# First version of a raw-Bass gated cross-attention kernel: split-float32r matmuls, per-batch attention loop, memory projection, gate and RMS-norm phases

A Trainium2 kernel in raw Bass, reviewed for correctness before it was run.

## The reference

~~~python
import numpy as np
import jax
import jax.numpy as jnp
def _softmax(x, axis=-1):
    return jax.nn.softmax(x, axis=axis)
def _gelu(x):
    return jax.nn.gelu(x, approximate=True)
def _silu(x):
    return jax.nn.silu(x)
def _sigmoid(x):
    return jax.nn.sigmoid(x)
def _layernorm(x, axis=-1, eps=1e-05):
    m = jnp.mean(x, axis=axis, keepdims=True)
    v = jnp.var(x, axis=axis, keepdims=True)
    return (x - m) / jnp.sqrt(v + eps)
def _scatter_add(tgt, idx, src, axis=0):
    return tgt.at[idx].add(src)
def _segment_sum(src, seg, n):
    return jax.ops.segment_sum(src, seg, n)
kernel_name = 'mk_xattn_seq_d1_seqx_r2_aae670'
def setup_inputs(seed: int=0):
    np.random.seed(seed)
    _w = jnp.asarray
    def _rec_inputs():
        import jax
        import jax.numpy as jnp
        _rk = jax.random.key(seed)
        x = -0.000125 + 0.9999 * jax.random.normal(jax.random.fold_in(_rk, 1), (8, 100, 1024), jnp.float32)
        _lenS = 100 - jax.random.randint(jax.random.fold_in(_rk, 7), (8,), 0, max(1, 100 // 4) + 1, jnp.int32)
        _lenS2 = 722 - jax.random.randint(jax.random.fold_in(_rk, 8), (8,), 0, max(1, 722 // 4) + 1, jnp.int32)
        _ctx_1024P = jax.random.normal(jax.random.fold_in(_rk, 11), (8, 16, 512), jnp.float32)
        _ctx_1024c = jax.random.dirichlet(jax.random.fold_in(_rk, 511), 0.3 * jnp.ones((16,), jnp.float32), (8, 722))
        _ctx_1024t = jnp.einsum('bsk,bkd->bsd', _ctx_1024c, _ctx_1024P)
        _ctx_1024t = _ctx_1024t * jax.lax.rsqrt(jnp.mean(jnp.square(_ctx_1024t)) + 1e-12) * 0.953939
        ctx_1024 = 4.13588e-05 + 0.999923 * (_ctx_1024t + 0.3 * jax.random.normal(jax.random.fold_in(_rk, 611), (8, 722, 512), jnp.float32))
        return (x, ctx_1024)
    x, ctx_1024 = _rec_inputs()
    def _L0_xattn_setup():
        import jax, jax.numpy as jnp
        import numpy as np
        EPS = 1e-06
        def _rmsnorm(x, w):
            var = jnp.mean(jnp.square(x), axis=-1, keepdims=True)
            return x * jax.lax.rsqrt(var + EPS) * w
        key = jax.random.key(seed)
        ks = jax.random.split(key, 6)
        B, N, M = (4, 2048, 1024)
        d_model, memory_dim = (1024, 512)
        hidden_states = jax.random.normal(ks[0], (B, N, d_model), dtype=jnp.float32)
        memory = jax.random.normal(ks[1], (B, M, memory_dim), dtype=jnp.float32)
        W_mem = jax.random.normal(ks[2], (d_model, memory_dim), dtype=jnp.float32) / np.sqrt(memory_dim)
        W_gate = jax.random.normal(ks[3], (d_model, 2 * d_model), dtype=jnp.float32) / np.sqrt(2 * d_model)
        b_gate = jax.random.normal(ks[4], (d_model,), dtype=jnp.float32) * 0.01
        norm_w = jnp.ones((d_model,), dtype=jnp.float32)
        return {'hidden_states': hidden_states, 'memory': memory, 'W_mem': W_mem, 'W_gate': W_gate, 'b_gate': b_gate, 'norm_w': norm_w}
    _L0_xattn_all = _L0_xattn_setup()
    _L0_xattn_in = {k: v for k, v in _L0_xattn_all.items() if k in ('W_mem', 'W_gate', 'b_gate', 'norm_w')}
    del _L0_xattn_all
    return {'x': x, 'ctx_1024': ctx_1024, 'L0_xattn_W_mem': _L0_xattn_in['W_mem'], 'L0_xattn_W_gate': _L0_xattn_in['W_gate'], 'L0_xattn_b_gate': _L0_xattn_in['b_gate'], 'L0_xattn_norm_w': _L0_xattn_in['norm_w']}
def reference(x, ctx_1024, L0_xattn_W_mem, L0_xattn_W_gate, L0_xattn_b_gate, L0_xattn_norm_w):
    import jax
    import jax.numpy as jnp
    def _L0_xattn_ref(hidden_states, memory, W_mem, W_gate, b_gate, norm_w):
        import jax, jax.numpy as jnp
        import numpy as np
        EPS = 1e-06
        def _rmsnorm(x, w):
            var = jnp.mean(jnp.square(x), axis=-1, keepdims=True)
            return x * jax.lax.rsqrt(var + EPS) * w
        D = hidden_states.shape[-1]
        memory_proj = jnp.einsum('bme,de->bmd', memory, W_mem)
        scores = jnp.einsum('bnd,bmd->bnm', hidden_states, memory_proj) / jnp.sqrt(jnp.float32(D))
        attn = jax.nn.softmax(scores, axis=-1)
        memory_context = jnp.einsum('bnm,bmd->bnd', attn, memory_proj)
        gate_input = jnp.concatenate([hidden_states, memory_context], axis=-1)
        gate = jax.nn.sigmoid(jnp.einsum('bnf,df->bnd', gate_input, W_gate) + b_gate)
        fused = hidden_states + gate * memory_context
        return _rmsnorm(fused, norm_w)
    x = _L0_xattn_ref(x, ctx_1024, L0_xattn_W_mem, L0_xattn_W_gate, L0_xattn_b_gate, L0_xattn_norm_w)
    return x
_drawn_inputs = setup_inputs
def setup_inputs(seed=0):
    import zlib
    import numpy as np
    out = dict(_drawn_inputs(seed))
    spreads = {'L0_xattn_norm_w': (1.0, 0.2)}
    factors = {'L0_xattn_b_gate': 50.344}
    for name, (base, spread) in spreads.items():
        noise = np.random.default_rng([zlib.crc32(name.encode()), seed]).standard_normal(out[name].shape)
        drawn = base * np.exp(spread * noise) if base else spread * noise
        out[name] = jnp.asarray(drawn.astype(out[name].dtype))
    for name, factor in factors.items():
        out[name] = (out[name] * factor).astype(out[name].dtype)
    return out
~~~

## The kernel

A first version; none has passed the check yet.

The kernel computes gated cross-attention with RMS norm on transposed activations. It folds the memory projection into the query (`x @ W_mem`) and applies `W_mem` again only to the attended context. Every large matmul splits each operand into a float32r high part and a residual and sums three products, so the result stays close to fp32. The x half of the gate is computed inside the attention loop to keep TensorE busy, and each engine streams its own loop under explicit semaphores. Buffers of the later phases reuse the SBUF of the attention phase.

~~~python
from contextlib import ExitStack
import concourse.bass as bass
from concourse import mybir
B, N, D = 8, 100, 1024
M, C = 722, 512
P = 128
R = B * N
H = R // 2
KD, KC = D // P, C // P
MT = M // P
ML = M - MT * P
MH = M // 2
BANK = 512
WB = KD * P
EPS = 1e-6
J_MEM = 0
J_GX = J_MEM + KD // 2
J_MC = J_GX + KD
J_G2 = J_MC + KD // 2
STEPS = 2 * KD
def build(nc, xT, ctxT, ctxN, w_mem, w_gate_x, w_mem_t, w_gate_mc, b_gate, norm_w, outT):
    F32, F32R = mybir.dt.float32, mybir.dt.float32r
    ALU, ACT, AX = mybir.AluOpType, mybir.ActivationFunctionType, mybir.AxisListType
    top = ExitStack()
    with top:
        def sb(scope, name, shape, dt=F32):
            return scope.enter_context(nc.sbuf_tensor(name, shape, dt))
        def sem(name):
            return top.enter_context(nc.semaphore(name))
        act_hi = sb(top, "act_hi", [P, KD, R], F32R)
        act_lo = sb(top, "act_lo", [P, KD, R], F32R)
        q_hi = sb(top, "q_hi", [P, KC, R], F32R)
        q_lo = sb(top, "q_lo", [P, KC, R], F32R)
        acc = sb(top, "acc", [P, KD, R])
        w_stage = sb(top, "w_stage", [P, 2, WB])
        w_hi = [sb(top, f"w_hi{i}", [P, WB], F32R) for i in range(2)]
        w_lo = [sb(top, f"w_lo{i}", [P, WB], F32R) for i in range(2)]
        ident = sb(top, "ident", [N, N])
        bias_t = sb(top, "bias_t", [P, KD])
        norm_t = sb(top, "norm_t", [P, KD])
        eps_t = sb(top, "eps_t", [P, 1])
        top_score = sb(top, "top_score", [N, 1])
        neg_top = sb(top, "neg_top", [N, 1])
        row_sum = sb(top, "row_sum", [N, 1])
        row_inv = sb(top, "row_inv", [N, 1])
        with ExitStack() as attn:
            ct_stage = sb(attn, "ct_stage", [P, KC, M])
            cn_stage = sb(attn, "cn_stage", [P, MT + 1, C])
            ct_hi = sb(attn, "ct_hi", [P, KC, M], F32R)
            ct_lo = sb(attn, "ct_lo", [P, KC, M], F32R)
            cn_hi = sb(attn, "cn_hi", [P, MT + 1, C], F32R)
            cn_lo = sb(attn, "cn_lo", [P, MT + 1, C], F32R)
            qb_hi = sb(attn, "qb_hi", [P, KC, N], F32R)
            qb_lo = sb(attn, "qb_lo", [P, KC, N], F32R)
            probs = sb(attn, "probs", [N, M])
            pt_hi = sb(attn, "pt_hi", [P, MT + 1, N], F32R)
            pt_lo = sb(attn, "pt_lo", [P, MT + 1, N], F32R)
            pc = sb(attn, "pc", [N, C])
        mc = sb(top, "mc", [P, KD, R])
        x_again = sb(top, "x_again", [P, 2, H])
        gate = sb(top, "gate", [P, 2, H])
        square = sb(top, "square", [P, 2, H])
        square_sum = sb(top, "square_sum", [P, 2, H])
        rms_inv = sb(top, "rms_inv", [P, 2, H])
        mean_w = sb(top, "mean_w", [P, P])
        ps = top.enter_context(nc.psum_tensor("ps", [P, 8 * BANK], F32))
        def bank(i, cols, rows=P, at=0):
            return ps[0:rows, i * BANK + at:i * BANK + at + cols]
        scores = ps[0:N, 0:2 * (BANK + 1)].rearrange("p (h m) -> p h m", h=2)[:, :, 0:MH]
        GXB, PTB, PTB5, PCB = 2, 4, 5, 6
        G2B, MSB = 4, 6
        gx_ps = ps[:, GXB * BANK:(GXB + 2) * BANK].rearrange("p (h m) -> p h m", h=2)[:, :, 0:H]
        x_in = [sem(f"x_in{k}") for k in range(KD)]
        w_in = [sem(f"w_in{s}") for s in range(2)]
        ct_in = [sem(f"ct_in{s}") for s in range(2)]
        cn_in = [sem(f"cn_in{s}") for s in range(2)]
        const_in = sem("const_in")
        xa_in = [sem(f"xa_in{s}") for s in range(2)]
        stored = sem("stored")
        x_hi_done, x_lo_done = sem("x_hi_done"), sem("x_lo_done")
        w_hi_done, w_lo_done = sem("w_hi_done"), sem("w_lo_done")
        ct_hi_done, ct_lo_done = sem("ct_hi_done"), sem("ct_lo_done")
        cn_hi_done, cn_lo_done = sem("cn_hi_done"), sem("cn_lo_done")
        q_hi_done, q_lo_done = sem("q_hi_done"), sem("q_lo_done")
        pt_hi_done, pt_lo_done = sem("pt_hi_done"), sem("pt_lo_done")
        at_hi_done, at_lo_done = sem("at_hi_done"), sem("at_lo_done")
        mc_hi_done, mc_lo_done = sem("mc_hi_done"), sem("mc_lo_done")
        w_used = sem("w_used")
        q_made = sem("q_made")
        scores_made = sem("scores_made")
        probsT_made = sem("probsT_made")
        pc_made = sem("pc_made")
        pcT_made = sem("pcT_made")
        mc_made = sem("mc_made")
        gate_made = sem("gate_made")
        mean_made = sem("mean_made")
        consts_set = sem("consts_set")
        ident_zeroed = sem("ident_zeroed")
        qb_copied = sem("qb_copied")
        top_found, neg_top_set = sem("top_found"), sem("neg_top_set")
        exp_done = sem("exp_done")
        inv_set = sem("inv_set")
        pc_scaled = sem("pc_scaled")
        gx_saved = sem("gx_saved")
        mc_saved = sem("mc_saved")
        gate_summed = sem("gate_summed")
        gate_done = sem("gate_done")
        gated, fused = sem("gated"), sem("fused")
        squared, weighted = sem("squared"), sem("weighted")
        summed = sem("summed")
        root_done, inv_done = sem("root_done"), sem("inv_done")
        mean_w_set = sem("mean_w_set")
        out0_done, out1_done = sem("out0_done"), sem("out1_done")
        ct_rows = ctxT.rearrange("b c m -> (b c) m")
        cn_rows = ctxN.rearrange("b m c -> (b m) c")
        wgx_rows = w_gate_x.rearrange("t p n -> (t p) n")
        wg2_rows = w_gate_mc.rearrange("t p n -> (t p) n")
        block = top.enter_context(nc.Block())
        @block.sync
        def _(sp):
            def load_x(k):
                sp.dma_start(acc[:, k, :], xT[k * P:(k + 1) * P, :]).then_inc(x_in[k], 16)
            def load_w(j, src, slot):
                if not isinstance(j, int) or j >= 2:
                    sp.wait_ge(w_lo_done, j - 1)
                sp.dma_start(w_stage[:, slot, :], src).then_inc(w_in[slot], 16)
            def load_ctxT(b, first=False):
                for s in range(2):
                    if not first:
                        sp.wait_ge(ct_lo_done, 2 * b - 1 + s)
                    sp.dma_start(ct_stage[:, 2 * s:2 * s + 2, :],
                                 ct_rows[bass.ds(b * C + s * 2 * P, 2 * P), :]
                                 .rearrange("(k p) m -> p k m", p=P)).then_inc(ct_in[s], 16)
            def load_ctx(b, first=False):
                if not first:
                    sp.wait_ge(cn_lo_done, 2 * b - 1)
                sp.dma_start(cn_stage[:, 0:3, :], cn_rows[bass.ds(b * M, 3 * P), :]
                             .rearrange("(t p) c -> p t c", p=P)).then_inc(cn_in[0], 16)
                if not first:
                    sp.wait_ge(cn_lo_done, 2 * b)
                sp.dma_start(cn_stage[:, 3:MT, :], cn_rows[bass.ds(b * M + 3 * P, (MT - 3) * P), :]
                             .rearrange("(t p) c -> p t c", p=P)).then_inc(cn_in[1], 16)
                sp.dma_start(cn_stage[0:ML, MT, :],
                             cn_rows[bass.ds(b * M + MT * P, ML), :]).then_inc(cn_in[1], 16)
            load_x(0)
            load_w(0, w_mem[0], 0)
            load_x(1)
            load_x(2)
            load_w(1, w_mem[1], 1)
            load_x(3)
            load_x(4)
            load_x(5)
            load_w(2, w_mem[2], 0)
            load_x(6)
            load_x(7)
            load_w(3, w_mem[3], 1)
            load_ctxT(0, first=True)
            load_ctx(0, first=True)
            sp.dma_start(bias_t[:, :], b_gate).then_inc(const_in, 16)
            sp.dma_start(norm_t[:, :], norm_w).then_inc(const_in, 16)
            load_w(J_GX, w_gate_x[0], 0)
            load_w(J_GX + 1, w_gate_x[1], 1)
            def ahead(b, slot):
                load_w(J_GX + 2 + b, wgx_rows[bass.ds((b + 2) * P, P), :], slot)
                load_ctxT(b + 1)
                load_ctx(b + 1)
            with sp.Fori(0, B // 2 - 1) as i:
                b = 2 * i
                ahead(b, 0)
                ahead(b + 1, 1)
            load_w(J_MC, w_mem_t[0], 0)
            load_ctxT(B - 1)
            load_ctx(B - 1)
            load_w(J_MC + 1, w_mem_t[1], 1)
            load_w(J_MC + 2, w_mem_t[2], 0)
            load_w(J_MC + 3, w_mem_t[3], 1)
            load_w(J_G2, w_gate_mc[0], 0)
            def load_x_again(t, slot, half, tile, first=False):
                if not first:
                    sp.wait_ge(fused, t - 1)
                sp.dma_start(x_again[:, slot, :],
                             xT[bass.ds(tile * P, P), half * H:half * H + H]).then_inc(xa_in[slot], 16)
            sp.wait_ge(mc_made, 1)
            load_x_again(0, 0, 0, 0, first=True)
            load_x_again(1, 1, 0, 1, first=True)
            load_w(J_G2 + 1, w_gate_mc[1], 1)
            with sp.Fori(0, KD // 2 - 1) as i:
                t = 2 * i
                for u in range(2):
                    load_w(J_G2 + 2 + t + u, wg2_rows[bass.ds((t + u + 2) * P, P), :], u)
                    load_x_again(t + u + 2, u, 0, t + u + 2)
            with sp.Fori(0, KD // 2) as i:
                t = 2 * i
                for u in range(2):
                    load_w(J_G2 + KD + t + u, wg2_rows[bass.ds((t + u) * P, P), :], u)
                    load_x_again(t + u + KD, u, 1, t + u)
            out_v = outT.rearrange("(k p) r -> p k r", p=P)
            sp.wait_ge(out0_done, KD)
            sp.dma_start(out_v[:, :, 0:H], acc[:, :, 0:H]).then_inc(stored, 16)
            for k in range(KD):
                sp.wait_ge(out1_done, k + 1)
                sp.dma_start(out_v[:, k, H:R], acc[:, k, H:R]).then_inc(stored, 16)
            sp.wait_ge(stored, 16 * (KD + 1))
        @block.tensor
        def _(pe):
            def three(outs, weight, stream, first, last):
                (wh, wl), done = weight, None
                for wgt, part in ((wh, 0), (wh, 1), (wl, 0)):
                    for h, o in enumerate(outs):
                        done = nc.tensor.matmul(o, wgt, stream[h][part],
                                                start=first and wgt is wh and part == 0,
                                                stop=last and wgt is wl)
                return done
            def w_tile(slot, i):
                return w_hi[slot][:, i * P:(i + 1) * P], w_lo[slot][:, i * P:(i + 1) * P]
            def halves(hi, lo, k):
                return [(hi[:, k, h * H:(h + 1) * H], lo[:, k, h * H:(h + 1) * H]) for h in range(2)]
            for k in range(KD):
                if k % 2 == 0:
                    pe.wait_ge(w_lo_done, k // 2 + 1)
                pe.wait_ge(x_lo_done, k + 1)
                last_k = k == KD - 1
                if not last_k:
                    for c in range(KC):
                        done = three([bank(c, H), bank(c + 4, H)], w_tile(k // 2 % 2, k % 2 * 4 + c),
                                     halves(act_hi, act_lo, k), k == 0, False)
                else:
                    for h in range(2):
                        for c in range(KC):
                            done = three([bank(c + 4 * h, H)], w_tile(k // 2 % 2, k % 2 * 4 + c),
                                         halves(act_hi, act_lo, k)[h:h + 1], False, True)
                            if (h, c) != (1, KC - 1):
                                done.then_inc(q_made, 1)
                if k % 2 == 1:
                    done.then_inc(w_used, 1)
            def step(b, slot):
                pe.wait_ge(ct_lo_done, 2 * b + 2)
                pe.wait_ge(qb_copied, b + 1)
                for k in range(KC):
                    for lhs, rhs, part in ((qb_hi, ct_hi, 0), (qb_hi, ct_lo, 1), (qb_lo, ct_hi, 2)):
                        for h in range(2):
                            at = h * (MH - 1)
                            done = nc.tensor.matmul(bank(h, MH + 1, N), lhs[:, k, :],
                                                    rhs[:, k, at:at + MH + 1],
                                                    start=k == 0 and part == 0,
                                                    stop=k == KC - 1 and part == 2)
                done.then_inc(scores_made, 1)
                pe.wait_ge(w_lo_done, J_GX + 1 + b)
                pe.wait_ge(gx_saved, 2 * b + 2)
                def gate_x(k0, k1):
                    for k in range(k0, k1):
                        last = three([bank(GXB, H), bank(GXB + 1, H)], w_tile(slot, k),
                                     halves(act_hi, act_lo, k), k == 0, k == KD - 1)
                    return last
                gate_x(0, 4)
                pe.wait_ge(exp_done, b + 1)
                for t in range(MT + 1):
                    rows = P if t < MT else ML
                    o = bank(PTB, N, P, t * N) if t < MT else bank(PTB5, N, ML, KC * N)
                    done = nc.tensor.transpose(o, probs[:, t * P:t * P + rows], ident[:, :])
                done.then_inc(probsT_made, 1)
                gate_x(4, 6)
                pe.wait_ge(pt_lo_done, b + 1)
                pe.wait_ge(cn_lo_done, 2 * b + 2)
                for t in range(MT + 1):
                    rows = P if t < MT else ML
                    for lhs, rhs, part in ((pt_hi, cn_hi, 0), (pt_hi, cn_lo, 1), (pt_lo, cn_hi, 2)):
                        done = nc.tensor.matmul(bank(PCB, C, N), lhs[0:rows, t, :], rhs[0:rows, t, :],
                                                start=t == 0 and part == 0, stop=t == MT and part == 2)
                done.then_inc(pc_made, 1)
                gate_x(6, 8).then_inc(w_used, 1)
                pe.wait_ge(pc_scaled, b + 1)
                for c in range(KC):
                    done = nc.tensor.transpose(bank(PTB5, N, P, c * N), pc[:, c * P:(c + 1) * P],
                                               ident[:, :])
                done.then_inc(pcT_made, 1)
            pe.wait_ge(q_lo_done, 2 * KC)
            pe.wait_ge(consts_set, 1)
            with pe.Fori(0, B // 2) as i:
                b = 2 * i
                step(b, 0)
                step(b + 1, 1)
            pe.wait_ge(at_lo_done, B)
            pe.wait_ge(gx_saved, 2 * B + 2)
            def mc_block(q, slot, free):
                pe.wait_ge(w_lo_done, J_MC + 1 + q)
                for u in range(2):
                    if free:
                        pe.wait_ge(mc_lo_done, 2 * q + u - 1)
                        pe.wait_ge(mc_saved, 2 * q + u - 1)
                    for k in range(KC):
                        done = three([bank(2 * u, H), bank(2 * u + 1, H)], w_tile(slot, u * KC + k),
                                     halves(q_hi, q_lo, k), k == 0, k == KC - 1)
                    done.then_inc(mc_made, 1)
            mc_block(0, 0, False)
            mc_block(1, 1, True)
            mc_block(2, 0, True)
            mc_block(3, 1, True)
            def gate_mc(t, h, slot, free):
                pe.wait_ge(w_lo_done, J_G2 + 1 + t)
                if free:
                    pe.wait_ge(gate_summed, t - 1)
                for k in range(KD):
                    done = three([bank(G2B + slot, H)], w_tile(slot, k),
                                 halves(act_hi, act_lo, k)[h:h + 1], k == 0, k == KD - 1)
                done.then_inc(gate_made, 1)
            def mean_square(h):
                pe.wait_ge(summed, KD * (h + 1))
                nc.tensor.matmul(bank(MSB, H), mean_w[:, :], square_sum[:, h, :],
                                 start=True, stop=True).then_inc(mean_made, 1)
            pe.wait_ge(mc_lo_done, KD)
            gate_mc(0, 0, 0, False)
            gate_mc(1, 0, 1, False)
            with pe.Fori(1, KD // 2) as i:
                t = 2 * i
                gate_mc(t, 0, 0, True)
                gate_mc(t + 1, 0, 1, True)
            gate_mc(KD, 1, 0, True)
            gate_mc(KD + 1, 1, 1, True)
            mean_square(0)
            with pe.Fori(KD // 2 + 1, STEPS // 2) as i:
                t = 2 * i
                gate_mc(t, 1, 0, True)
                gate_mc(t + 1, 1, 1, True)
            mean_square(1)
        @block.scalar
        def _(act):
            def split_w(j, slot, free=None):
                act.wait_ge(w_in[slot], 8 * (j - slot) + 16)
                if free is not None:
                    act.wait_ge(*free)
                elif not isinstance(j, int) or j >= 2:
                    act.wait_ge(w_used, j - 1)
                nc.scalar.activation(w_hi[slot][:, :], w_stage[:, slot, :], ACT.Copy).then_inc(w_hi_done, 1)
            def split_x(k):
                act.wait_ge(x_in[k], 16)
                nc.scalar.activation(act_hi[:, k, :], acc[:, k, :], ACT.Copy).then_inc(x_hi_done, 1)
            def split_ctxT(b):
                if not isinstance(b, int) or b > 0:
                    act.wait_ge(scores_made, b)
                for s in range(2):
                    act.wait_ge(ct_in[s], 16 * b + 16)
                    nc.scalar.activation(ct_hi[:, 2 * s:2 * s + 2, :], ct_stage[:, 2 * s:2 * s + 2, :],
                                         ACT.Copy).then_inc(ct_hi_done, 1)
            def split_ctx(b):
                if not isinstance(b, int) or b > 0:
                    act.wait_ge(pc_made, b)
                act.wait_ge(cn_in[0], 16 * b + 16)
                nc.scalar.activation(cn_hi[:, 0:3, :], cn_stage[:, 0:3, :], ACT.Copy).then_inc(cn_hi_done, 1)
                act.wait_ge(cn_in[1], 32 * b + 32)
                nc.scalar.activation(cn_hi[:, 3:MT, :], cn_stage[:, 3:MT, :], ACT.Copy)
                nc.scalar.activation(cn_hi[0:ML, MT, :], cn_stage[0:ML, MT, :], ACT.Copy).then_inc(cn_hi_done, 1)
            split_x(0)
            split_w(0, 0)
            split_x(1)
            split_x(2)
            split_w(1, 1)
            split_x(3)
            split_x(4)
            split_w(2, 0)
            split_x(5)
            split_x(6)
            split_x(7)
            split_w(3, 1)
            split_ctxT(0)
            split_ctx(0)
            split_w(J_GX, 0)
            for h in range(2):
                for c in range(KC):
                    if (h, c) != (1, KC - 1):
                        act.wait_ge(q_made, h * KC + c + 1)
                    else:
                        act.wait_ge(w_used, KD // 2)
                    nc.scalar.activation(q_hi[:, c, h * H:(h + 1) * H], bank(c + 4 * h, H),
                                         ACT.Copy).then_inc(q_hi_done, 1)
            def step(b, slot, more):
                act.wait_ge(neg_top_set, b + 1)
                nc.scalar.activation(probs[:, :].rearrange("p (h m) -> p h m", h=2), scores, ACT.Exp,
                                     bias=neg_top[:, :], scale=float(D) ** -0.5,
                                     accum_out=row_sum[:, :]).then_inc(exp_done, 1)
                if more:
                    split_ctxT(b + 1)
                act.wait_ge(probsT_made, b + 1)
                nc.scalar.activation(pt_hi[:, 0:MT, :], bank(PTB, MT * N).rearrange("p (t n) -> p t n", n=N),
                                     ACT.Copy)
                nc.scalar.activation(pt_hi[0:ML, MT, :], bank(PTB5, N, ML, KC * N), ACT.Copy).then_inc(pt_hi_done, 1)
                split_w(J_GX + 1 + b, 1 - slot)
                act.wait_ge(pc_made, b + 1)
                act.wait_ge(inv_set, b + 1)
                nc.scalar.activation(pc[:, :], bank(PCB, C, N), ACT.Copy,
                                     scale=row_inv[:, :]).then_inc(pc_scaled, 1)
                if more:
                    split_ctx(b + 1)
                act.wait_ge(w_used, J_GX + 1 + b)
                nc.scalar.activation(acc[:, bass.ds(b, 1), 0:H].rearrange("p k r -> p (k r)"), bank(GXB, H),
                                     ACT.Copy).then_inc(gx_saved, 1)
                act.wait_ge(pcT_made, b + 1)
                nc.scalar.activation(q_hi[:, :, bass.ds(b * N, N)],
                                     bank(PTB5, KC * N).rearrange("p (c n) -> p c n", n=N),
                                     ACT.Copy).then_inc(at_hi_done, 1)
            with act.Fori(0, B // 2 - 1) as i:
                b = 2 * i
                step(b, 0, True)
                step(b + 1, 1, True)
            step(B - 2, 0, True)
            step(B - 1, 1, False)
            split_w(J_MC + 1, 1)
            def mc_tile(k, u):
                act.wait_ge(mc_made, k + 1)
                src = ps[:, 2 * u * BANK:(2 * u + 2) * BANK].rearrange("p (h m) -> p h m", h=2)[:, :, 0:H]
                nc.scalar.activation(act_hi[:, bass.ds(k, 1), :].rearrange("p k (h r) -> p (k h) r", h=2), src,
                                     ACT.Copy).then_inc(mc_hi_done, 1)
                nc.scalar.activation(mc[:, bass.ds(k, 1), :].rearrange("p k (h r) -> p (k h) r", h=2), src,
                                     ACT.Copy).then_inc(mc_saved, 1)
            def mc_pair(q, slot):
                mc_tile(2 * q, 0)
                mc_tile(2 * q + 1, 1)
                split_w(J_MC + 2 + q, slot, (mc_made, 2 * q + 2))
            with act.Fori(0, KD // 4) as i:
                q = 2 * i
                mc_pair(q, 0)
                mc_pair(q + 1, 1)
            act.wait_ge(const_in, 32)
            def gate_step(t, k, h, slot, more):
                if more:
                    split_w(J_G2 + 2 + t, slot, (gate_made, t + 1))
                act.wait_ge(gate_summed, t + 1)
                nc.scalar.activation(gate[:, slot, :], gate[:, slot, :], ACT.Sigmoid,
                                     bias=bias_t[:, bass.ds(k, 1)]).then_inc(gate_done, 1)
                act.wait_ge(fused, t + 1)
                if not isinstance(t, int) or t >= 2:
                    act.wait_ge(summed, t - 1)
                rows = acc[:, bass.ds(k, 1), h * H:(h + 1) * H].rearrange("p k r -> p (k r)")
                nc.scalar.activation(square[:, slot, :], rows, ACT.Square).then_inc(squared, 1)
                act.wait_ge(squared, t + 1)
                nc.scalar.activation(rows, rows, ACT.Copy, scale=norm_t[:, bass.ds(k, 1)]).then_inc(weighted, 1)
            def root(h):
                act.wait_ge(mean_made, h + 1)
                nc.scalar.activation(rms_inv[:, h, :], bank(MSB, H), ACT.Sqrt,
                                     bias=eps_t[:, :]).then_inc(root_done, 1)
            gate_step(0, 0, 0, 0, True)
            gate_step(1, 1, 0, 1, True)
            with act.Fori(1, KD // 2) as i:
                t = 2 * i
                gate_step(t, t, 0, 0, True)
                gate_step(t + 1, t + 1, 0, 1, True)
            gate_step(KD, 0, 1, 0, True)
            gate_step(KD + 1, 1, 1, 1, True)
            root(0)
            with act.Fori(KD // 2 + 1, STEPS // 2 - 1) as i:
                t = 2 * i
                gate_step(t, t - KD, 1, 0, True)
                gate_step(t + 1, t + 1 - KD, 1, 1, True)
            gate_step(STEPS - 2, KD - 2, 1, 0, False)
            gate_step(STEPS - 1, KD - 1, 1, 1, False)
            root(1)
        @block.vector
        def _(dve):
            def minus(out, whole, hi):
                return nc.vector.tensor_tensor(out, whole, hi.bitcast(F32), ALU.subtract)
            def split_w(j, slot):
                dve.wait_ge(w_hi_done, j + 1)
                minus(w_lo[slot][:, :], w_stage[:, slot, :], w_hi[slot][:, :]).then_inc(w_lo_done, 1)
            def split_x(k):
                dve.wait_ge(x_hi_done, k + 1)
                minus(act_lo[:, k, :], acc[:, k, :], act_hi[:, k, :]).then_inc(x_lo_done, 1)
            def split_ctxT(b):
                for s in range(2):
                    dve.wait_ge(ct_hi_done, 2 * b + s + 1)
                    minus(ct_lo[:, 2 * s:2 * s + 2, :], ct_stage[:, 2 * s:2 * s + 2, :],
                          ct_hi[:, 2 * s:2 * s + 2, :]).then_inc(ct_lo_done, 1)
            def split_ctx(b):
                dve.wait_ge(cn_hi_done, 2 * b + 1)
                minus(cn_lo[:, 0:3, :], cn_stage[:, 0:3, :], cn_hi[:, 0:3, :]).then_inc(cn_lo_done, 1)
                dve.wait_ge(cn_hi_done, 2 * b + 2)
                minus(cn_lo[:, 3:MT, :], cn_stage[:, 3:MT, :], cn_hi[:, 3:MT, :])
                minus(cn_lo[0:ML, MT, :], cn_stage[0:ML, MT, :], cn_hi[0:ML, MT, :]).then_inc(cn_lo_done, 1)
            split_x(0)
            split_w(0, 0)
            split_x(1)
            split_x(2)
            split_w(1, 1)
            split_x(3)
            split_x(4)
            split_w(2, 0)
            split_x(5)
            split_x(6)
            split_x(7)
            split_w(3, 1)
            split_ctxT(0)
            split_ctx(0)
            split_w(J_GX, 0)
            for h in range(2):
                for c in range(KC):
                    dve.wait_ge(q_hi_done, h * KC + c + 1)
                    done = minus(q_lo[:, c, h * H:(h + 1) * H], bank(c + 4 * h, H),
                                 q_hi[:, c, h * H:(h + 1) * H]).then_inc(q_lo_done, 1)
            dve.wait_ge(q_lo_done, 2 * KC)
            nc.vector.memset(eps_t[:, :], EPS).then_inc(gx_saved, 2)
            def step(b, slot, more):
                dve.wait_ge(scores_made, b + 1)
                nc.vector.reduce_max(top_score[:, :], scores, AX.XY).then_inc(top_found, 1)
                dve.wait_ge(top_found, b + 1)
                nc.vector.tensor_scalar(neg_top[:, :], top_score[:, :], -float(D) ** -0.5, None,
                                        ALU.mult).then_inc(neg_top_set, 1)
                if more:
                    split_ctxT(b + 1)
                dve.wait_ge(exp_done, b + 1)
                nc.vector.reciprocal(row_inv[:, :], row_sum[:, :]).then_inc(inv_set, 1)
                dve.wait_ge(pt_hi_done, b + 1)
                minus(pt_lo[:, 0:MT, :], bank(PTB, MT * N).rearrange("p (t n) -> p t n", n=N), pt_hi[:, 0:MT, :])
                minus(pt_lo[0:ML, MT, :], bank(PTB5, N, ML, KC * N), pt_hi[0:ML, MT, :]).then_inc(pt_lo_done, 1)
                split_w(J_GX + 1 + b, 1 - slot)
                dve.wait_ge(w_used, J_GX + 1 + b)
                nc.vector.tensor_copy(acc[:, bass.ds(b, 1), H:R].rearrange("p k r -> p (k r)"),
                                      bank(GXB + 1, H)).then_inc(gx_saved, 1)
                dve.wait_ge(at_hi_done, b + 1)
                minus(q_lo[:, :, bass.ds(b * N, N)], bank(PTB5, KC * N).rearrange("p (c n) -> p c n", n=N),
                      q_hi[:, :, bass.ds(b * N, N)]).then_inc(at_lo_done, 1)
                if more:
                    split_ctx(b + 1)
            with dve.Fori(0, B // 2 - 1) as i:
                b = 2 * i
                step(b, 0, True)
                step(b + 1, 1, True)
            step(B - 2, 0, True)
            step(B - 1, 1, False)
            split_w(J_MC + 1, 1)
            dve.wait_ge(mc_made, 1)
            nc.vector.memset(mean_w[:, :], 1.0 / D).then_inc(mean_w_set, 1)
            nc.vector.memset(square_sum[:, :, :], 0.0).then_inc(mean_w_set, 1)
            def mc_tile(k, u):
                dve.wait_ge(mc_hi_done, k + 1)
                src = ps[:, 2 * u * BANK:(2 * u + 2) * BANK].rearrange("p (h m) -> p h m", h=2)[:, :, 0:H]
                minus(act_lo[:, bass.ds(k, 1), :].rearrange("p k (h r) -> p (k h) r", h=2), src,
                      act_hi[:, bass.ds(k, 1), :].rearrange("p k (h r) -> p (k h) r", h=2)).then_inc(mc_lo_done, 1)
            def mc_pair(q, slot):
                mc_tile(2 * q, 0)
                mc_tile(2 * q + 1, 1)
                split_w(J_MC + 2 + q, slot)
            with dve.Fori(0, KD // 4) as i:
                q = 2 * i
                mc_pair(q, 0)
                mc_pair(q + 1, 1)
            dve.wait_ge(mc_saved, KD)
            dve.wait_ge(mean_w_set, 2)
            def gate_step(t, k, h, slot, more):
                rows = acc[:, bass.ds(k, 1), h * H:(h + 1) * H].rearrange("p k r -> p (k r)")
                mc_rows = mc[:, bass.ds(k, 1), h * H:(h + 1) * H].rearrange("p k r -> p (k r)")
                dve.wait_ge(gate_made, t + 1)
                nc.vector.tensor_tensor(gate[:, slot, :], bank(G2B + slot, H), rows, ALU.add).then_inc(gate_summed, 1)
                dve.wait_ge(gate_done, t + 1)
                nc.vector.tensor_tensor(gate[:, slot, :], gate[:, slot, :], mc_rows, ALU.mult).then_inc(gated, 1)
                dve.wait_ge(xa_in[slot], 8 * (t - slot) + 16)
                dve.wait_ge(gated, t + 1)
                nc.vector.tensor_tensor(rows, gate[:, slot, :], x_again[:, slot, :], ALU.add).then_inc(fused, 1)
                if more:
                    split_w(J_G2 + 2 + t, slot)
                dve.wait_ge(squared, t + 1)
                if not isinstance(t, int) or t > 0:
                    dve.wait_ge(summed, t)
                nc.vector.tensor_tensor(square_sum[:, h, :], square_sum[:, h, :], square[:, slot, :],
                                        ALU.add).then_inc(summed, 1)
            def invert(h):
                dve.wait_ge(root_done, h + 1)
                nc.vector.reciprocal(rms_inv[:, h, :], rms_inv[:, h, :]).then_inc(inv_done, 1)
            gate_step(0, 0, 0, 0, True)
            gate_step(1, 1, 0, 1, True)
            with dve.Fori(1, KD // 2) as i:
                t = 2 * i
                gate_step(t, t, 0, 0, True)
                gate_step(t + 1, t + 1, 0, 1, True)
            gate_step(KD, 0, 1, 0, True)
            gate_step(KD + 1, 1, 1, 1, True)
            invert(0)
            with dve.Fori(KD // 2 + 1, STEPS // 2 - 1) as i:
                t = 2 * i
                gate_step(t, t - KD, 1, 0, True)
                gate_step(t + 1, t + 1 - KD, 1, 1, True)
            gate_step(STEPS - 2, KD - 2, 1, 0, False)
            gate_step(STEPS - 1, KD - 1, 1, 1, False)
            invert(1)
            dve.wait_ge(weighted, STEPS)
            dve.wait_ge(inv_done, 2)
            for k in range(KD):
                nc.vector.tensor_tensor(acc[:, k, H:R], acc[:, k, H:R], rms_inv[:, 1, :],
                                        ALU.mult).then_inc(out1_done, 1)
        @block.gpsimd
        def _(pool):
            nc.gpsimd.memset(ident[:, :], 0.0).then_inc(ident_zeroed, 1)
            pool.wait_ge(ident_zeroed, 1)
            nc.gpsimd.affine_select(out=ident[:, :], in_=ident[:, :], compare_op=ALU.not_equal, fill=1.0,
                                    base=0, pattern=[[-1, N]], channel_multiplier=1).then_inc(consts_set, 1)
            def copy_q(b):
                nc.gpsimd.tensor_copy(qb_hi[:, :, :], q_hi[:, :, bass.ds(b * N, N)])
                nc.gpsimd.tensor_copy(qb_lo[:, :, :], q_lo[:, :, bass.ds(b * N, N)]).then_inc(qb_copied, 1)
            pool.wait_ge(q_lo_done, 2 * KC)
            copy_q(0)
            with pool.Fori(1, B) as b:
                pool.wait_ge(scores_made, b)
                copy_q(b)
            pool.wait_ge(inv_done, 1)
            pool.wait_ge(weighted, KD)
            for k in range(KD):
                nc.gpsimd.tensor_tensor(acc[:, k, 0:H], acc[:, k, 0:H], rms_inv[:, 0, :],
                                        ALU.mult).then_inc(out0_done, 1)
def kernel(x, ctx_1024, L0_xattn_W_mem, L0_xattn_W_gate, L0_xattn_b_gate, L0_xattn_norm_w):
    import numpy as np
    import concourse.bacc as bacc
    from concourse.bass_utils import run_bass_kernel_spmd
    x, ctx, wm, wg = (np.asarray(a) for a in (x, ctx_1024, L0_xattn_W_mem, L0_xattn_W_gate))
    wg = wg.reshape(KD, P, 2, KD, P).transpose(2, 0, 4, 3, 1)
    arrays = {
        "xT": x.reshape(R, D).T,
        "ctxT": ctx.transpose(0, 2, 1),
        "ctxN": ctx,
        "w_mem": wm.reshape(KD // 2, 2, P, C).transpose(0, 2, 1, 3).reshape(KD // 2, P, WB),
        "w_gate_x": wg[0].reshape(KD, P, WB),
        "w_mem_t": wm.reshape(KD // 2, 2, P, KC, P).transpose(0, 4, 1, 3, 2).reshape(KD // 2, P, WB),
        "w_gate_mc": wg[1].reshape(KD, P, WB),
        "b_gate": np.asarray(L0_xattn_b_gate).reshape(KD, P).T,
        "norm_w": np.asarray(L0_xattn_norm_w).reshape(KD, P).T,
    }
    arrays = {k: np.ascontiguousarray(v) for k, v in arrays.items()}
    nc = bacc.Bacc("TRN2", target_bir_lowering=False, num_devices=1)
    args = [nc.dram_tensor(k, v.shape, mybir.dt.from_np(v.dtype), kind="ExternalInput").ap()
            for k, v in arrays.items()]
    out = nc.dram_tensor("outT", (D, R), mybir.dt.float32, kind="ExternalOutput").ap()
    build(nc, *args, out)
    got = run_bass_kernel_spmd(nc, [arrays], core_ids=[0]).results[0]["outT"]
    return np.ascontiguousarray(got.T).reshape(B, N, D)
~~~

## The check

The check is the build for the chip, then a run in the instruction-level simulator with its race detector on. The run must end, and the outputs must be finite and agree with the reference within bounds. The ways it can end:

A. it passes
B. a data race: two accesses to the same memory (SBUF, PSUM or DRAM) that nothing orders, a PSUM bank conflict among them
C. a semaphore race: a wait that different increments can meet, or an increment or clear that is not ordered with a wait and can change what the wait sees
D. deadlock or hang: instructions wait on each other for ever, whether the build finds the cycle, the simulator stops, or the run times out
E. NaN or inf turns up in an output or on the way
F. wrong values: finite, but they differ from the reference by more than the check allows
G. a read of memory that was never written or still holds another tile's data, or an access out of bounds
H. the build refuses the kernel: no space, an operand or instruction that the hardware rules do not allow, or a check of the builder such as low-precision accumulation
I. the chip stops the program with an error

## The review, before the run

**SBUF space.** The long-lived tensors take about 127,460 bytes per partition and the `attn` scope 84,456. Together that is 211,916 of roughly 212,992 usable bytes, so it fits narrowly. The later tensors (42,112 bytes) lie over `ct_stage`, `cn_stage`, `ct_hi` and part of `ct_lo`. Their first writers wait on `mc_made`, directly or through a chain. PE raises `mc_made` after every scores and context matmul, so the reuse is ordered.

**Weight ring.** The 32 tiles are numbered 0 to 31.
- A load waits `w_lo_done >= j - 1`, so split j-2 has finished with `w_stage`.
- `w_in[slot]` is awaited at `8 * (j - slot) + 16`, which is 16 per use of the slot.
- `w_hi` is freed by `w_used >= j - 1`, then `(mc_made, 2 * q + 2)`, then `(gate_made, t + 1)`. Each matches the tile two back.

**Attention loop.**
- Scores banks 0 and 1: DVE's max precedes ACT's `Exp` through `neg_top_set`. PE passed `exp_done >= b` before it writes them again.
- Score columns: half 1 starts at rhs column 360 in PSUM column 512. The view with stride 513 therefore reads m = 361..721. The 362-column width is even.
- Bank 5 holds the last probability tile (columns 400..499) and the transposed context (0..399). PE's wait on `exp_done` covers the earlier `at_hi` and `at_lo` reads, because both precede that step's max and exp in engine order.
- Banks 2 and 3: ACT reads one and DVE the other. `gx_saved` starts at 2 and gains 2 per step. PE waits `2 * b + 2`, which needs both readers, and neither can run ahead because `w_used` gates them.
- `qb`, `probs`, `pt`, `pc`, `row_inv` and `neg_top` each have a wait before reuse.
- `q_hi` is overwritten only in slice b, after Pool copied that slice.

**Loads.** `ct_in` gains 16 per batch. `cn_in[1]` gets two DMAs and is awaited at `32 * b + 32`. Only 82 rows of the last tile are loaded, and only those are used.

**Gate phase.**
- `x_again` waits `fused >= t - 1`, and `square` waits `summed >= t - 1`.
- DVE waits on `gated` and `summed` before its own dependent reads.
- `mean_square` waits `summed` at 8 and 16.
- SP, ACT, DVE and PE advance in a consistent order, and no waiting cycle was found.
- Stores end at 16 * 9 = 144, which matches.

**Layouts and numerics.** The `w_mem`, `w_mem_t` and gate transposes give the right stationary operands. Softmax subtracts the scaled maximum. The three-product split keeps the error small. `accum_out` covers both halves.

**Builder risk.** `then_inc(gx_saved, 2)` on a compute instruction is unusual. So is merging a size-1 dynamic dimension with a sliced row in `"p k r -> p (k r)"`. Neither is clearly refused.

**Least trusted place: `mc_tile`.** ACT reads `src`, which is banks 2u and 2u+1 on all 128 partitions, into `act_hi` and raises `mc_hi_done`. It then reads the same `src` a second time into `mc` and raises `mc_saved`.

DVE waits only `dve.wait_ge(mc_hi_done, k + 1)` before its `minus` reads the same `src`. Its only wait on the second copy is `dve.wait_ge(mc_saved, KD)`, after the whole loop. PE's double wait on `mc_lo_done` and `mc_saved` protects the next write, but it does not separate the two readers.

For tile 0, ACT's second pass covers 800 elements per partition and starts as DVE is released, so the two passes overlap for most of their length. The same holds for all eight tiles.

The Trainium skill's PSUM page says that two engines touching one bank and quadrant at once collide, ScalarE read against VectorE read included. It says the readers mostly get wrong data. Every other bank shared by ACT and DVE has an ordered handoff, and this one has none.

A detector that counts only pairs with a write would let it through. One that holds banks exclusive will report it. Making DVE wait `mc_saved >= k + 1` would close it.

**Chances:** A 35%, B 47%, C 3%, D 3%, E 1%, F 3%, G 2%, H 5%, I 1%.

Forecast: B

## The result

The version failed with a data race.

~~~text
PsumBankConflict: PSUM bank conflict (core 0): DVE READ(ps) and the earlier Activation READ(ps) both use PSUM bank 0, partitions 0-31, and nothing orders them: the earlier instruction is Activation instruction #120 and engine DVE is only synchronized with Activation instructions through #119. Two engines may not access one 2048-byte PSUM bank within the same 32-partition quadrant at the same time, reads included and whether or not their bytes overlap (here partitions 0-127 on Activation and 0-127 on DVE): the bank is one single-ported RAM per partition and the hardware does not arbitrate. On trn2 the NEFF runs to completion and NRT reports TRAINIUM_NC_ERROR_TYPE_PSUM_COLLISION (NRT_EXEC_COMPLETED_WITH_ERR, code 1004), a colliding read can return corrupted data and a colliding Activation or DVE write is mostly dropped; measured for every pairing of a PE write, an Activation read or write and a DVE read or write in one block, clean across quadrants and across banks. Order the two with a semaphore wait, or put them on different banks. (neuron-cc's scheduler fences such pairs, in a pass concourse does not run; Tile serializes the accesses to each PSUM bank.)
Prior Instruction I-1479 : ACT Activation out=[dt.float32@mc_set:R[Activation_tmp_1477][[6400, 128], [1, 800]]] in=[dt.float32@ps_set:[[4096, 128], [512, 2], [1, 400]], 0, 1, 0] func=ActivationFunctionType.Copy  update:S[mc_saved]++1
Current Instruction I-1954 : DVE TensorTensor out=[dt.float32r@act_lo_set:R[DVE_tmp_1961][[6400, 128], [1, 800]]] in=[dt.float32@ps_set:[[4096, 128], [512, 2], [1, 400]], dt.float32@act_hi_set:R[DVE_tmp_1959][[6400, 128], [1, 800]]] op=AluOpType.subtract  update:S[mc_lo_done]++1
~~~

## The repair

A later version passed the same check. Against the failing version:

~~~diff
--- before.py
+++ after.py
@@ -84,7 +84,7 @@
         q_hi_done, q_lo_done = sem("q_hi_done"), sem("q_lo_done")
         pt_hi_done, pt_lo_done = sem("pt_hi_done"), sem("pt_lo_done")
         at_hi_done, at_lo_done = sem("at_hi_done"), sem("at_lo_done")
-        mc_hi_done, mc_lo_done = sem("mc_hi_done"), sem("mc_lo_done")
+        mc_lo_done = sem("mc_lo_done")
         w_used = sem("w_used")
         q_made = sem("q_made")
         scores_made = sem("scores_made")
@@ -286,7 +286,6 @@
                 pe.wait_ge(w_lo_done, J_MC + 1 + q)
                 for u in range(2):
                     if free:
-                        pe.wait_ge(mc_lo_done, 2 * q + u - 1)
                         pe.wait_ge(mc_saved, 2 * q + u - 1)
                     for k in range(KC):
                         done = three([bank(2 * u, H), bank(2 * u + 1, H)], w_tile(slot, u * KC + k),
@@ -409,7 +408,7 @@
                 act.wait_ge(mc_made, k + 1)
                 src = ps[:, 2 * u * BANK:(2 * u + 2) * BANK].rearrange("p (h m) -> p h m", h=2)[:, :, 0:H]
                 nc.scalar.activation(act_hi[:, bass.ds(k, 1), :].rearrange("p k (h r) -> p (k h) r", h=2), src,
-                                     ACT.Copy).then_inc(mc_hi_done, 1)
+                                     ACT.Copy)
                 nc.scalar.activation(mc[:, bass.ds(k, 1), :].rearrange("p k (h r) -> p (k h) r", h=2), src,
                                      ACT.Copy).then_inc(mc_saved, 1)
             def mc_pair(q, slot):
@@ -530,10 +529,9 @@
             nc.vector.memset(mean_w[:, :], 1.0 / D).then_inc(mean_w_set, 1)
             nc.vector.memset(square_sum[:, :, :], 0.0).then_inc(mean_w_set, 1)
             def mc_tile(k, u):
-                dve.wait_ge(mc_hi_done, k + 1)
-                src = ps[:, 2 * u * BANK:(2 * u + 2) * BANK].rearrange("p (h m) -> p h m", h=2)[:, :, 0:H]
-                minus(act_lo[:, bass.ds(k, 1), :].rearrange("p k (h r) -> p (k h) r", h=2), src,
-                      act_hi[:, bass.ds(k, 1), :].rearrange("p k (h r) -> p (k h) r", h=2)).then_inc(mc_lo_done, 1)
+                dve.wait_ge(mc_saved, k + 1)
+                minus(*(a[:, bass.ds(k, 1), :].rearrange("p k r -> p (k r)") for a in (act_lo, mc, act_hi)))\
+                    .then_inc(mc_lo_done, 1)
             def mc_pair(q, slot):
                 mc_tile(2 * q, 0)
                 mc_tile(2 * q + 1, 1)
@@ -542,7 +540,6 @@
                 q = 2 * i
                 mc_pair(q, 0)
                 mc_pair(q + 1, 1)
-            dve.wait_ge(mc_saved, KD)
             dve.wait_ge(mean_w_set, 2)
             def gate_step(t, k, h, slot, more):
                 rows = acc[:, bass.ds(k, 1), h * H:(h + 1) * H].rearrange("p k r -> p (k r)")
~~~

## Which parts matter

Each of these was run through the same check:

- only the part of the repair at lines 289 to 289 (from `pe.wait_ge(mc_lo_done, 2 * q + u - 1)`) of the failing version: failed with a data race, as before
- only the part of the repair at lines 412 to 412 (from `ACT.Copy).then_inc(mc_hi_done, 1)`) of the failing version: deadlocked ("DeadlockException: Deadlock detected! / simulate(): machine quiescent with 5 timeline(s) still parked — deadlock: /   core 0 I-216: parked on SemWait { wait: SyncWait { sync_type: semaphore, id: 121, ant_name: Some("w_lo_done"), wait_mode: sem_ge_imm, wait_value: Some(15), wait_reg: None }, receive_overhead_ns: 0 }")
- only the part of the repair at lines 533 to 536 (from `dve.wait_ge(mc_hi_done, k + 1)`) of the failing version: passed the check
- only the part of the repair at lines 545 to 545 (from `dve.wait_ge(mc_saved, KD)`) of the failing version: failed with a data race, as before

## Why

**The fault.** In the memory-projection phase, ACT reads the same PSUM source twice per tile. `mc_tile` on ACT first copies `src` into `act_hi` and signals `ACT.Copy).then_inc(mc_hi_done, 1)`. It then copies the same `src` into `mc` and signals `ACT.Copy).then_inc(mc_saved, 1)`. The first signal therefore fires between two reads of the same two banks.

DVE waits only on that first signal, `dve.wait_ge(mc_hi_done, k + 1)`, and then reads `src` in `minus`. Nothing makes it wait for the second ACT read. Its only wait on `mc_saved`, `dve.wait_ge(mc_saved, KD)`, comes after the whole loop.

**How the message comes about.** The prior instruction is an ACT Copy that updates `mc_saved`. The current one is a DVE subtract that updates `mc_lo_done`.

The ACT numbers fit a count of its activations in code order:
- 12 splits of x and W and 6 for the first context and gate tile make 18.
- The 8 `q_hi` copies bring it to 26.
- Seven attention steps of 12 and a last one of 7 bring it to 117.
- `split_w(J_MC + 1, 1)` is 118.

In `mc_tile(0, 0)` the `act_hi` copy is then 119 and the `mc` copy 120. That is exactly "synchronized with Activation instructions through #119", with #120 unordered. Bank 0 agrees with u = 0.

**What the repair does.** The change at lines 533 to 536 passed on its own. DVE now waits `mc_saved >= k + 1` and subtracts `act_hi` from `mc` in SBUF, so it no longer reads PSUM in this phase. This is a cure: the second reader of the bank is gone, and the wait orders the `mc` read after ACT's write. That wait also covers `act_hi`, whose copy comes earlier on ACT.

**What the other parts do.**
- Dropping PE's `mc_lo_done` wait (line 289) alone left the race. It is a cleanup: with DVE out of these banks, `mc_saved` covers the only reader left.
- Dropping `dve.wait_ge(mc_saved, KD)` (line 545) alone left the race. The new per-tile waits reach 8 and make it redundant.
- Dropping the `mc_hi_done` increment (line 412) alone deadlocked, because DVE still waited on it.

In that deadlock, DVE has finished `split_w(J_MC + 1, 1)`, so `w_lo_done` is 14. It stops at `mc_hi_done >= 1` in its first `mc_tile`, before the split that would give 15. The printed wait for 15 fits SP at `load_w(J_G2, w_gate_mc[0], 0)`, which needs j - 1 = 15. PE also needs 15, but only in `mc_block(2, 0, True)`. It is already held in `mc_block(1, 1, True)` on `mc_lo_done >= 1`. DVE, on a semaphore that nothing raises, is the root.

**Not settled.** The passing part changes the wait and the operand together. Changing only the wait to `mc_saved`, with `minus` still reading `src`, should order the two reads by the code, but it was not run. Changing only the operand to `mc` while waiting on `mc_hi_done` would leave DVE's read of `mc` unordered with ACT's write; this was not run either. The tool stopped at the first conflict, so no run shows that the later tiles were reported.

## On a chip

It would do harm on a chip if the two reads overlap in time: the skill's PSUM page records a ScalarE read against a VectorE read in one bank and quadrant as raising `PSUM_COLLISION`, with status 1004 and mostly wrong data for the readers. The tool message gives the same status and says that a colliding read can return corrupted data. This kernel itself was not run on a chip, so how often the reads would overlap is not shown.

## The review in hindsight

The forecast was right and named the same pair of instructions as the tool. The deciding step was to notice that ACT "then reads the same `src` a second time into `mc`", while DVE's wait is on the signal raised before that read. Setting PE's double wait aside was also correct: "it does not separate the two readers."

The review left 35% on a pass and noted that a detector that counts only pairs with a write would let the fault through. The skill's PSUM page lists read against read as a collision, and the check turned out to enforce that.

Its proposed cure, "Making DVE wait `mc_saved >= k + 1` would close it", is half of the part that passed. The other half moves the operand from PSUM to `mc`, and the wait was not run alone. Its statement that every other bank shared by ACT and DVE has an ordered handoff fits the pass obtained by changing that one place.

## What to carry to other kernels

When an engine reads a PSUM bank more than once, find which of its reads carries the signal that the next engine waits on. A signal on any read but the last leaves the later reads unordered unless another wait covers them, and two reads by different engines of one bank and quadrant at the same time collide as a read and a write do. If an SBUF copy of the same unrounded values already exists, letting the second engine wait for it and read it takes that read out of the bank. When such a signal is retired, move its waiters first: removing only the increment deadlocked here.
